# A change to a kernel

A Trainium2 kernel in raw Bass. Each change is traced through the code before it is run; then its result is given, and at the end why.

## The inputs

From the reference program:

~~~python
kernel_name = 'mk_sandwich_d1_jaxref_r4_9d0476'
~~~

The reference program's inputs, by name, type and shape:

~~~text
L0_attn_x: float32 [4, 1024, 256]
L0_attn_W_dq: float32 [64, 256]
L0_attn_W_uq: float32 [256, 64]
L0_attn_W_dkv: float32 [64, 256]
L0_attn_W_uk: float32 [256, 64]
L0_attn_W_uv: float32 [256, 64]
L0_attn_W_o: float32 [256, 256]
L0_ffn_Wg: float32 [256, 8]
L0_ffn_gamma: float32 [8, 256]
L0_ffn_beta: float32 [8, 256]
L0_ffn_W1: float32 [8, 256, 1024]
L0_ffn_b1: float32 [8, 1024]
L0_ffn_W2: float32 [8, 1024, 256]
L0_ffn_b2: float32 [8, 256]
~~~

## The kernel

This version passes the check below. Parts that the changes do not touch are left out, as marked.

~~~python
from contextlib import ExitStack
import numpy as np
import concourse.bass as bass
from concourse import mybir
F32 = mybir.dt.float32
F32R = mybir.dt.float32r
BF16 = mybir.dt.bfloat16
ALU = mybir.AluOpType
ACT = mybir.ActivationFunctionType
AX = mybir.AxisListType
P = 128
B, T, C = 4, 1024, 256
N = B * T
NH, HS, KVL = 16, 16, 64
CT = C // P
CH = 512
NCH = T // CH
TC = CH // P
TB = T // P
GH = 4
NG = NH // GH
# ... lines 22 to 25 left out
SCRATCH = "Internal"
def settle(eng, passed):
    eng.sem_inc(passed, 1)
class Store:
    def __init__(self, nc, ctx, tag):
        self.nc, self.ctx, self.tag = nc, ctx, tag
    def sb(self, name, shape, dt=F32):
        return self.ctx.enter_context(self.nc.sbuf_tensor(f"{self.tag}_{name}", shape, dt))
    def ps(self, name, shape, dt=F32):
        return self.ctx.enter_context(self.nc.psum_tensor(f"{self.tag}_{name}", shape, dt))
    def sem(self, name):
        return self.ctx.enter_context(self.nc.semaphore(f"{self.tag}_{name}"))
NSL = NG
E, F = 8, 1024
HALF_W = C * F // P
# ... lines 41 to 53 left out
def load_group(sp, d, slots, b, g):
    slot = g % NSL
# ... lines 56 to 67 left out
def project(nc, d, keep, slots):
    with ExitStack() as ctx:
# ... lines 70 to 85 left out
        rstd = s.sb("rstd", [P, 2, TC])
# ... lines 87 to 97 left out
        w_in = s.sem("w_in")
# ... lines 99 to 102 left out
        consts = s.sem("consts")
# ... lines 104 to 107 left out
        stored = [s.sem(f"stored{u}") for u in range(2)]
# ... lines 109 to 301 left out
STEPS = [(c, j, p) for c, j in BLOCKS for p in range(2)]
# ... lines 303 to 305 left out
def max_units():
    out = []
    def add(heads, pieces):
# ... lines 309 to 334 left out
def bank_jobs():
# ... lines 336 to 343 left out
    out, step, done = [[] for _ in STEPS], 0, 0
# ... lines 345 to 356 left out
def attend(nc, d, keep, slots):
    with ExitStack() as ctx:
# ... lines 359 to 368 left out
        ot = s.sb("ot", [P, CH])
        sums = s.sb("sums", [P, 2, TC, GH, VW])
# ... lines 371 to 386 stand in the diff
        bank_read = [s.sem(f"bank_read{i}") for i in range(NBK)]
        raw_in, split_hi, split_lo, split_out = (s.sem(n) for n in ("raw_in", "split_hi", "split_lo", "split_out"))
        pm_done, nh_hi, nh_done = (s.sem(n) for n in ("pm_done", "nh_hi", "nh_done"))
# ... lines 390 to 407 left out
        with nc.Block() as block:
            @block.sync
            def _(sp):
                def max_rows(g, b, n):
                    sp.wait_ge(bank_read[n % NBK], turns(b, n) + 1)
                    slot = g % NSL
                    for h in range(GH):
                        r = 64 * (h % 2) + KR
                        sp.dma_start(qg[slot][r:r + 2, h // 2, :].bitcast(F32).rearrange("k (t q) -> k t q", q=P),
                                     mt[h * 2 * TB:(h + 1) * 2 * TB, :].bitcast(F32)).then_inc(m_in[slot], 16)
# ... lines 418 to 424 left out
                def fetch_raw(expert, which):
                    if which == 0:
                        sp.dma_start(raw[:].rearrange("p (k f) -> p k f", k=CT),
                                     d["w1"][bass.ds(expert, 1)].rearrange("o (k p) f -> (o p) k f", p=P)).then_inc(raw_in, 16)
                    else:
                        sp.dma_start(raw[:].rearrange("p (k c) -> p k c", c=C),
                                     d["w2"][bass.ds(expert, 1)].rearrange("o (k p) c -> (o p) k c", p=P)).then_inc(raw_in, 16)
                def keep_split(b, g):
# ... lines 433 to 436 left out
                    sp.wait_ge(split_out, at(b, g, 32, 32))
                    if ahead(b, g, 1):
# ... lines 439 to 445 stand in the diff
                            sp.wait_ge(pv_done, at(b, g, NB, NPT))
                            load_group(sp, d, slots, b, g + 3)
# ... lines 448 to 469 stand in the diff
                    half = 1 - c
                    dst = y[:, b * NG + g + c, half * TC:(half + 1) * TC, :].rearrange("p t (h w) -> p t h w", h=GH)
# ... lines 472 to 474 left out
                    pool.tensor_tensor(dst, got[:, :, :, 0:HS], rec[:, c].unsqueeze(3).to_broadcast([P, TC, GH, HS]),
                                       ALU.mult).then_inc(y_done, 1)
                def clear(b, g, blk):
# ... lines 478 to 481 left out
                    pool.affine_select(square, square, [[0, GH], [1, P]], ALU.is_ge, 0.0, base=0,
                                       channel_multiplier=-1).then_inc(masked, 1)
                def split(b, g):
                    pool.wait_ge(raw_in, at(b, g, 16, 16))
                    for n in range(2):
                        part = slice(n * HALF_W // 2, (n + 1) * HALF_W // 2)
                        pool.tensor_copy(raw_hi[:, part], raw[:, part]).then_inc(split_hi, 1)
                    for n in range(2):
                        part = slice(n * HALF_W // 2, (n + 1) * HALF_W // 2)
# ... lines 491 to 506 left out
            def _(pe):
                pe.nop().then_inc(pv_done, NPT)
# ... lines 509 to 513 left out
                def unit(b, g, m, out):
                    heads, pieces = UNITS[m]
                    slot = g % NSL
                    if m == 0:
                        pe.wait_ge(loaded[slot], at(b, g // NSL * NSL, LOADS, NSL * LOADS + ONES))
# ... lines 519 to 544 left out
                def scores(b, g, k):
                    c, j, p = STEPS[k]
                    slot, out = g % NSL, ps_s[k % 2]
                    if k == 0:
                        pe.wait_ge(m_in[slot], at(b, g // NSL * NSL, 16, 64))
# ... lines 550 to 555 left out
                def values(b, g, blk):
                    c, j = BLOCKS[blk]
                    slot = g % NSL
                    if blk in DIAG:
                        pe.wait_ge(masked, at(b, g, len(DIAG), DIAG.index(blk) + 1))
# ... lines 561 to 588 left out
            def _(act):
                act.nop().then_inc(ex_done, 2)
                act.nop().then_inc(y_done, 2)
                def fill_mt(b, g, half, n, at_b):
                    act.wait_ge(bank_made[n % NBK], turns(at_b, n) + 1)
                    if half == 1:
                        act.nop().then_inc(bank_read[n % NBK], 1)
# ... lines 596 to 610 left out
                def body(b):
                    for g, steps in enumerate(numbered(b)[0]):
                        for k, (c, j, p) in enumerate(STEPS):
# ... lines 614 to 617 left out
                            act.activation(pt[:, blk % NPT, 2 * p:2 * p + 2, off:CH], ps_s[k % 2][:, :, off:CH],
                                           ACT.Exp, scale=HS ** -0.5).then_inc(ex_done, 1)
# ... lines 620 to 634 left out
            def _(dve):
                def unit(b, g, m, src):
                    heads, pieces = UNITS[m]
                    _, _, keys, place = pieces[0]
# ... lines 639 to 661 left out
                def job(b, g, what, n):
                    kind, more, m = what
# ... lines 664 to 683 left out
K = 2
FT = F // P
XT = 256
# ... lines 687 to 702 stand in the diff
        mv = s.sb("mv", [P, 3, TB, 2])
        veps = s.sb("veps", [P, 3, TB])
        rstd = s.sb("rstd", [P, 3, TB])
# ... lines 706 to 708 left out
        xfT = s.sb("xfT", [P, 2, CT, P])
        wg = s.sb("wg", [P, CT, E])
# ... lines 711 to 717 stand in the diff
        best = s.sb("best", [P, TB, 8])
        order = s.sb("order", [P, TB, 8], mybir.dt.uint32)
        which = s.sb("which", [P, K, TB])
        pick = s.sb("pick", [P, K, TB, E])
        taken = s.sb("taken", [P, TB, E], BF16)
        part = s.sb("part", [P, E])
        total = s.sb("total", [P, E], BF16)
        assert TILES <= 256
        efirst = s.sb("efirst", [P, E])
# ... lines 727 to 738 stand in the diff
        hit = s.sb("hit", [P, K, TB, E])
        slot_f = s.sb("slot_f", [P, K, TB])
        de = s.sb("de", [P, TILES])
# ... lines 742 to 749 left out
        ps_r = s.ps("ps_r", [P, TB, E])
        ps_n = s.ps("ps_n", [P, E])
# ... lines 752 to 757 stand in the diff
            s.sem(n) for n in ("ve_done", "yn_done", "x1_done", "xf_done", "xh_done"))
        turned, turn_kept, gated, ranked, weights_in, slots_in, gb_made = (
            s.sem(n) for n in ("turned", "turn_kept", "gated", "ranked", "weights_in", "slots_in", "gb_made"))
        exp_done, scattered, picked, owned, xf_kept, root_done = (
            s.sem(n) for n in ("exp_done", "scattered", "picked", "owned", "xf_kept", "root_done"))
        counting, counted, pad_known, padded, rows_known = (
            s.sem(n) for n in ("counting", "counted", "pad_known", "padded", "rows_known"))
        def tile(buf, b, t):
            return buf[:, bass.ds(b * TB + t, 1), :].rearrange("p o c -> p (o c)")
        def head_tile(b, t):
            return y[:, bass.ds(b * NG + 1, NG), t, :]
        def by_group(buf, t):
            return buf[:, t].rearrange("p (g w) -> p g w", g=NG)
        with nc.Block() as block:
            @block.sync
# ... lines 773 to 791 stand in the diff
                pool.memset(mhalf[:], -0.5).then_inc(consts, 1)
# ... lines 793 to 802 stand in the diff
                    settle(pool, keep["passed"])
                    pool.tensor_scalar(veps[:, n], mv[:, n, :, 1], MOE_EPS if n == 2 else LN_EPS, None, ALU.add
                                       ).then_inc(ve_done, 1)
                    pool.tensor_scalar(nmean[:, n], mv[:, n, :, 0], -1.0, None, ALU.mult).then_inc(ve_done, 1)
                    pool.wait_ge(ve_done, call * 2 + 2)
                    pool.tensor_tensor(rstd[:, n], veps[:, n], mhalf[:], ALU.pow).then_inc(root_done, 1)
                    pool.wait_ge(root_done, call + 1)
                    pool.tensor_tensor(shift[:, n], nmean[:, n], rstd[:, n], ALU.mult).then_inc(rs, 1)
                def scatter(b, first, last):
                    pool.wait_ge(slots_in, b + 1)
                    pool.wait_ge(xh_done, b + 1)
                    for n in range(first, last):
                        t, k = b * TB + n // K, n % K
                        pool.indirect_dma_start(d["xs"], bass.IndirectOffsetOnAxis(ap=slot[:, k, t:t + 1], axis=0),
                                                xh[:, t, :], None).then_inc(scattered, 16)
# ... lines 818 to 827 left out
                pool.wait_ge(scattered, 16 * K * TILES)
            @block.vector
            def _(dve):
                dve.wait_ge(consts, 3)
# ... lines 832 to 839 left out
                def residual(b):
                    dve.wait_ge(xf_in, b * 16 + 16)
                    for t in range(TB):
                        dve.wait_ge(yn_done, b * TB + t + 1)
                        dve.tensor_tensor(head_tile(b, t), tile(xf, b, t).rearrange("p (g w) -> p g w", g=NG),
                                          by_group(yn, t), ALU.add).then_inc(x1_done, 1)
                    dve.wait_ge(x1_done, b * TB + TB)
                def normalise(b, call):
                    dve.wait_ge(rs, call + 1)
                    dve.wait_ge(xf_kept, b + 1)
                    for t in range(TB):
                        dve.tensor_scalar(by_group(xb, t), head_tile(b, t), mv[:, 1, t, 0:1], rstd[:, 1, t:t + 1],
                                          ALU.subtract, ALU.mult).then_inc(xf_done, 1)
                    dve.wait_ge(xf_done, b * TB + TB)
                STEPS_B = 10
                def pick_experts(b):
                    n = 0
                    def then(ins):
                        nonlocal n
                        n += 1
                        ins.then_inc(step, 1)
                        dve.wait_ge(step, b * STEPS_B + (n + START))
# ... lines 862 to 865 left out
                    then(ins)
                    settle(dve, keep["passed"])
                    for t in range(TB):
# ... lines 869 to 874 stand in the diff
                                                which[:, k].unsqueeze(2).to_broadcast([P, TB, E]), ALU.is_equal)
                    then(ins)
                    then(dve.tensor_tensor(taken[:], pick[:, 0], pick[:, 1], ALU.add))
                    dve.nop().then_inc(picked, 1)
                    dve.wait_ge(ranked, b + 1)
                    then(dve.tensor_tensor(place[:], ps_r[:], efirst[:].unsqueeze(1).to_broadcast([P, TB, E]), ALU.add))
                    for k in range(K):
                        ins = dve.tensor_tensor(hit[:, k], pick[:, k], place[:], ALU.mult)
# ... lines 883 to 891 stand in the diff
                    dve.nop().then_inc(counting, 1)
                START = 2
# ... lines 894 to 896 left out
                def body(b):
# ... lines 898 to 900 left out
                    normalise(b, b * 3 + 1)
                    moments(2, lambda t: xb[:, t], b * 3 + 3)
# ... lines 903 to 909 stand in the diff
                with dve.Fori(1, B - 1) as b:
                    body(b)
# ... lines 912 to 916 left out
                def then(ins):
                    nonlocal n
                    n += 1
                    ins.then_inc(step, 1)
                    dve.wait_ge(step, n)
# ... lines 922 to 924 left out
                dve.nop().then_inc(pad_known, 1)
                dve.nop().then_inc(weights_in, 1)
# ... lines 927 to 931 left out
                then(dve.tensor_scalar(tiles_f[:], ps_n[:], float(XT - 1), float(XT), ALU.add, ALU.max))
                then(dve.tensor_copy(tiles_i[:], tiles_f[:]))
                then(dve.tensor_scalar(tiles_i[:], tiles_i[:], XT.bit_length() - 1, None, ALU.logical_shift_right))
                then(dve.tensor_copy(tiles_f[:], tiles_i[:]))
# ... lines 936 to 949 stand in the diff
                then(dve.tensor_reduce(edges[:], edge[:], AX.X, ALU.add))
                dve.tensor_scalar(own[:, 0], ti[:], edges[:, 0:1], None, ALU.is_ge)
                then(dve.tensor_scalar(own[:, 1], ti[:], edges[:, 1:2], None, ALU.is_lt))
                dve.tensor_tensor(own[:, 0], own[:, 0], own[:, 1], ALU.mult).then_inc(owned, 1)
# ... lines 954 to 957 left out
                dve.nop().then_inc(rows_known, 1)
# ... lines 959 to 962 left out
            def _(act):
                act.nop().then_inc(turn_kept, 2)
                act.nop().then_inc(xf_kept, 1)
# ... lines 966 to 971 left out
                def keep_batch(b, call):
                    for t in range(TB):
                        act.wait_ge(turned, b * TB + t + 1)
                        act.wait_ge(gated, b * TB + t + 1)
                        act.activation(xfT[:, t % 2], ps_x[t % 2][:], ACT.Copy).then_inc(turn_kept, 1)
# ... lines 977 to 983 stand in the diff
                    act.activation(xf[:, bass.ds(b * TB, TB), :], xb[:], ACT.Copy).then_inc(xf_kept, 1)
                norm_y(0, 0)
                with act.Fori(0, B - 1) as b:
# ... lines 987 to 989 left out
                keep_batch(B - 1, 3 * B - 1)
                act.wait_ge(weights_in, 1)
# ... lines 992 to 998 stand in the diff
                        if t < TB:
                            pe.wait_ge(xf_done, b * TB + t + 1)
# ... lines 1001 to 1018 left out
                pe.matmul(ps_n[:], ones_sq[:], total[:], start=True, stop=True).then_inc(counted, 1)
# ... lines 1020 to 1026 left out
def experts(nc, d, keep):
    with ExitStack() as ctx:
        s = Store(nc, ctx, "moe")
        ident, base, gb = keep["ident"], keep["base"], keep["gb"]
        w1 = [keep["w1_0"], [s.sb(f"w1{p}", [P, CT, F], F32R) for p in "hl"]]
# ... lines 1032 to 1038 stand in the diff
        hT = [s.sb(f"hT{p}", [P, FT, XT], F32R) for p in "hl"]
        o = s.sb("o", [P, 2, C])
        ps_x = s.ps("ps_x", [P, CT, XT])
        ps_h = [s.ps(f"ps_h{i}", [P, XT]) for i in range(4)]
        ps_o = [s.ps(f"ps_o{i}", [P, C]) for i in range(2)]
        NHB = len(ps_h)
        w_in, w_used = [keep["w_in0"], s.sem("w_in1")], s.sem("w_used")
        b_in = [s.sem(f"b_in{r}") for r in range(2)]
# ... lines 1047 to 1053 stand in the diff
                bounds = [eng.value_load(base[0:1, bass.ds(q * 2 + r, 1)], min_val=min(r, 1), max_val=NT - 1 if r == 0 else NT)
                          for r in range(3)]
                for r in range(2):
                    expert(q, r)
                    with eng.Fori(bounds[r], bounds[r + 1]) as i:
# ... lines 1059 to 1064 stand in the diff
                def tile_slots(i):
                    place = sp.value_load(keep["tile_row"][0:1, bass.ds(i, 1)], min_val=0, max_val=E * CAP // XT - 1)
                    return d["xs"][bass.ds(place * XT, XT), :].rearrange("(k p) c -> p k c", p=P)
                def fetch(slots):
                    sp.dma_start(rows[:], slots).then_inc(rows_in, 16)
# ... lines 1070 to 1114 stand in the diff
                    pe.wait_ge(xg_done, n)
                    for t in range(XT // P):
                        for k in range(CT):
# ... lines 1118 to 1120 left out
                def tile(r, i):
                    pe.wait_ge(xl_done, i + 1)
                    for f in range(FT):
                        pe.wait_ge(hf_done, i * FT + (f + 1))
                        n = 0
                        for k in range(CT):
                            for a, m in pieces:
                                ins = pe.matmul(ps_h[f % NHB][:], w1[r][a][:, k, f * P:(f + 1) * P], xT[m][:, k],
                                                start=(n == 0), stop=(n == 3 * CT - 1))
                                n += 1
                        ins.then_inc(h_made, 1)
                    turn(i + 2)
                    pe.wait_ge(o_done, i * 2 + 2)
                    for f in range(FT):
                        pe.wait_ge(hl_done, i * FT + (f + 1 + NHB))
                        for t in range(XT // P):
                            for a, m in pieces:
                                ins = pe.matmul(ps_o[t][:], hT[a][:, f, t * P:(t + 1) * P], w2[r][m][:, f],
                                                start=(f == 0 and (a, m) == pieces[0]),
                                                stop=(f == FT - 1 and (a, m) == pieces[-1]))
                    ins.then_inc(out_made, 1)
                def expert(q, r):
                    pe.wait_ge(w_in[r], q * 64 + 64)
                    settle(pe, keep["passed"])
                def leave(last):
                    pe.wait_ge(out_made, last)
                    pe.nop().then_inc(w_used, 1)
                each(pe, expert, tile, leave)
            @block.scalar
            def _(act):
                act.nop().then_inc(hf_done, NHB)
                act.nop().then_inc(xg_done, 1)
# ... lines 1153 to 1160 left out
                def tile(r, i):
                    for f in range(FT):
                        act.wait_ge(h_made, i * FT + (f + 1))
                        act.wait_ge(hl_done, i * FT + (f + 1))
                        act.activation(hf[:, f % NHB], ps_h[f % NHB][:], ACT.Relu, bias=b1[r][:, f:f + 1]).then_inc(hf_done, 1)
                    feed(bass.ds(i + 1, 1), i + 2)
                def expert(q, r):
                    act.wait_ge(b_in[r], q * 32 + 32)
                    settle(act, keep["passed"])
                each(act, expert, tile)
            @block.vector
# ... lines 1172 to 1178 stand in the diff
                feed(1)
                def tile(r, i):
                    for f in range(FT):
                        dve.wait_ge(hf_done, i * FT + (f + 1 + NHB))
                        dve.tensor_copy(hT[0][:, f], hf[:, f % NHB]).then_inc(hh_done, 1)
                        dve.wait_ge(hh_done, i * FT + (f + 1))
# ... lines 1185 to 1191 stand in the diff
                    dve.wait_ge(o_done, last * 2 + 2)
                    dve.nop().then_inc(b_used, 1)
                def expert(q, r):
                    dve.wait_ge(b_in[r], q * 32 + 32)
                    settle(dve, keep["passed"])
                each(dve, expert, tile, leave)
# ... lines 1198 to 1205 stand in the diff
        acc = s.sb("acc", [P, TILES, C])
        stats = s.sb("stats", [P, TILES, 6])
        mv = s.sb("mv", [P, TILES, 2])
        veps = s.sb("veps", [P, TILES])
        nmean = s.sb("nmean", [P, TILES])
        rstd = s.sb("rstd", [P, TILES])
        shift = s.sb("shift", [P, TILES])
        mhalf = s.sb("mhalf", [P, max(SIZES)])
        zn = s.sb("zn", [P, TILES, C])
        gathered = [s.sem(f"gathered{q}") for q in range(NQ)]
        consts, w0, w1, w2, st, ag, ve, rt, rs, zd, done, stored = (
            s.sem(n) for n in ("consts", "w0", "w1", "w2", "st", "ag", "ve", "rt", "rs", "zd", "done", "stored"))
        def part(q):
            return range(ENDS[q], ENDS[q + 1])
        with nc.Block() as block:
            @block.gpsimd
            def _(pool):
                pool.memset(mhalf[:], -0.5).then_inc(consts, 1)
                pool.wait_ge(consts, 1)
                def roots(q):
                    tiles = slice(ENDS[q], ENDS[q + 1])
                    pool.wait_ge(ag, ENDS[q + 1])
                    pool.tensor_scalar(veps[:, tiles], mv[:, tiles, 1], LN_EPS, None, ALU.add).then_inc(ve, 1)
                    pool.tensor_scalar(nmean[:, tiles], mv[:, tiles, 0], -1.0, None, ALU.mult).then_inc(ve, 1)
                    pool.wait_ge(ve, q * 2 + 2)
# ... lines 1231 to 1245 stand in the diff
                    act.activation(acc[:, t], xf[:, t], ACT.Identity, scale=wgt[:, 2, t:t + 1]).then_inc(w0, 1)
                for q in range(NQ):
                    act.wait_ge(rs, q + 1)
                    for t in part(q):
                        act.activation(zn[:, t], acc[:, t], ACT.Identity, scale=rstd[:, t:t + 1], bias=shift[:, t:t + 1]
# ... lines 1251 to 1264 stand in the diff
                                                 ).then_inc(w1, 1)
                    for t in part(q):
                        dve.wait_ge(w1, t + 1)
                        dve.scalar_tensor_tensor(acc[:, t], g[:, t, 1], wgt[:, 1, t:t + 1], acc[:, t], ALU.mult, ALU.add
                                                 ).then_inc(w2, 1)
                    for t in part(q):
                        dve.wait_ge(w2, t + 1)
                        dve.bn_stats(stats[:, t], acc[:, t]).then_inc(st, 1)
# ... lines 1273 to 1291 stand in the diff
        keep = {"ident": s.sb("ident", [P, P]), "passed": s.sem("passed"),
                "identb": s.sb("identb", [P, P], BF16), "future": s.sb("future", [P, P], BF16)}
        keep["y"] = s.sb("y", [P, B * NG + 1, TB, GH * HS])
        with ExitStack() as inner:
            slots = {part: [] for part in ("q", "k", "v", "loaded", "init")}
            add_slot(slots, Store(nc, inner, "slots"), 0)
            project(nc, d, keep, slots)
# ... lines 1299 to 1306 stand in the diff
        with ExitStack() as inner:
            w = Store(nc, inner, "weights")
            keep["w_in0"] = w.sem("in0")
# ... lines 1310 to 1314 left out
def kernel(**inputs):
# ... lines 1316 to 1320 left out
    arrays = {
# ... lines 1322 to 1324 left out
        "ident": np.eye(P, dtype=np.float32),
        "identb": np.eye(P).astype(ml_dtypes.bfloat16), "future": future.astype(ml_dtypes.bfloat16),
        "wg": w["Wg"], "before": np.triu(np.ones((P, P)), 1).astype(ml_dtypes.bfloat16),
# ... lines 1328 to 1333 stand in the diff
    nc = bacc.Bacc("TRN2", target_bir_lowering=False, num_devices=1)
    d = {}
    for name in _INS:
        arrays[name] = np.ascontiguousarray(arrays[name])
        d[name] = nc.dram_tensor(f"in_{name}", arrays[name].shape, mybir.dt.from_np(arrays[name].dtype),
                                 kind="ExternalInput").ap()
    d["qs"] = nc.dram_tensor("qs", (B, 2, NH * HS, T), F32, kind=SCRATCH).ap()
    d["ks"] = nc.dram_tensor("ks", (B, 2, NH * HS, T), F32, kind=SCRATCH).ap()
# ... lines 1342 to 1349 stand in the diff
    return r.results[0]["out_0"].reshape(B, T, C)
~~~

## The check

Each version is built for the chip and then run in the instruction-level simulator with its race detector on. The run must end, and the outputs must be finite and agree with the reference within bounds. A version can fail by a data race, a semaphore race, a deadlock, NaN or inf, wrong values, a read of memory that it has not written, or a refusal by the build. The simulator fills memory that was never written with NaN and refuses most reads of bytes that still belong to an earlier tile.

## Change 1, to the kernel above

~~~diff
--- before.py
+++ after.py
@@ -371,16 +371,13 @@
         rec = s.sb("rec", [P, 2, TC, GH])
         minus = s.sb("minus", [P, TC, GH])
         onesb = s.sb("onesb", [1, CH], BF16)
-        zeros = s.sb("zeros", [P, C])
         raw = s.sb("raw", [P, HALF_W])
         raw_hi = s.sb("raw_hi", [P, HALF_W], F32R)
-        blank_rows = NT * XT // (B * NG)
-        assert blank_rows % P == 0
         ps_s = [s.ps(f"ps_s{i}", [P, 2, CH]) for i in range(2)]
         ps_m = [s.ps(f"ps_m{i}", [P, CH]) for i in range(NBK)]
         ps_o = s.ps("ps_o", [P, CH])
         m_in = [s.sem(f"m_in{g}") for g in range(NSL)]
-        started, masked, blank = s.sem("started"), s.sem("masked"), s.sem("blank")
+        started, masked = s.sem("started"), s.sem("masked")
         st_made, ex_done, pv_done, ot_done, rec_done, y_done = (
             s.sem(n) for n in ("st_made", "ex_done", "pv_done", "ot_done", "rec_done", "y_done"))
         bank_made = [s.sem(f"bank_made{i}") for i in range(NBK)]
@@ -439,7 +436,6 @@
                         fetch_raw(b * (NG // 2) + (g + 1) // 2, (g + 1) % 2)
                 fetch_raw(0, 0)
                 max_rows(0, 0, first.index(("turn", 0, 0)))
-                sp.wait_ge(started, 2)
                 def body(b):
                     for g, steps in enumerate(numbered(b)[0]):
                         if ahead(b, g, 3):
@@ -448,22 +444,17 @@
                         if ahead(b, g, 1):
                             max_rows(g + 1, b, turn_job(steps))
                         keep_split(b, g)
-                        sp.dma_start(d["ys"][bass.ds(b * (NG * blank_rows) + g * blank_rows, blank_rows), :]
-                                     .rearrange("(p k) c -> p k c", p=P),
-                                     zeros[:].unsqueeze(1).to_broadcast([P, blank_rows // P, C])).then_inc(blank, 16)
                 with sp.Fori(0, B - 1) as b:
                     body(b)
                 body(B - 1)
-                sp.wait_ge(blank, 16 * B * NG)
             @block.gpsimd
             def _(pool):
                 pool.memset(onesb[:], 1.0).then_inc(started, 1)
-                pool.memset(zeros[:], 0.0).then_inc(started, 1)
                 pool.memset(minus[:], -1.0).then_inc(started, 1)
                 for g in range(1, NSL):
                     pool.memset(qg[g][:].bitcast(F32), 0.0).then_inc(slots["init"][g], 1)
                     pool.memset(kg[g][:].bitcast(F32), 0.0).then_inc(slots["init"][g], 1)
-                pool.wait_ge(started, 3)
+                pool.wait_ge(started, 2)
                 def divide(b, g, c, n):
                     pool.wait_ge(bank_read[n % NBK], turns(b, n) + 1)
                     pool.wait_ge(y_done, at(b, g, 2, c + 1))
@@ -687,16 +678,19 @@
 NT = K * N // XT + E
 CAP = N + XT
 MOE_EPS = 1e-6
+ROW = C + 2
 TILES = N // P
 def route(nc, d, keep):
     with ExitStack() as ctx:
         s = Store(nc, ctx, "route")
         ident = keep["ident"]
         y, xf = keep["y"], keep["xf"]
-        wgt, slot, base = keep["wgt"], keep["slot"], keep["base"]
+        wgt, base = keep["wgt"], keep["base"]
+        slot = s.sb("slot", [P, K, TILES], mybir.dt.uint32)
         gb = keep["gb"]
         w1, w2 = keep["w1_0"], keep["w2_0"]
-        xh = s.sb("xh", [P, TILES, C])
+        xh = s.sb("xh", [P, TILES, ROW])
+        home = s.sb("home", [P, TILES + 1])
         yn = s.sb("yn", [P, TB, C])
         xb = s.sb("xb", [P, TB, C])
         stats = s.sb("stats", [P, 3, TB, 6])
@@ -711,7 +705,7 @@
         before = s.sb("before", [P, P], BF16)
         ones = s.sb("ones", [P, TILES])
         ones_sq = s.sb("ones_sq", [P, P], BF16)
-        ei = s.sb("ei", [P, E])
+        ei = keep["ei"]
         ti = s.sb("ti", [E, NT + 2])
         gam = s.sb("gam", [E, 2, C])
         etile = s.sb("etile", [E, 1])
@@ -727,12 +721,7 @@
         place = s.sb("place", [P, TB, E])
         pad_f = s.sb("pad_f", [P, E])
         pad = s.sb("pad", [P, E], mybir.dt.int32)
-        zeros = s.sb("zeros", [P, C])
-        pick_all = s.sb("pick_all", [P, K, TILES, E])
-        slot_all = s.sb("slot_all", [P, K, TILES])
-        hit_all = s.sb("hit_all", [P, K, TILES, E])
-        moved = s.sb("moved", [P, K, TILES])
-        apart = s.sb("apart", [P, E])
+        zeros = s.sb("zeros", [P, ROW])
         tiles_i = s.sb("tiles_i", [P, E], mybir.dt.int32)
         tiles_f = s.sb("tiles_f", [P, E])
         base_f = s.sb("base_f", [P, E + 1])
@@ -752,6 +741,7 @@
         ps_t = s.ps("ps_t", [1, NT + 2])
         ps_b = s.ps("ps_b", [P, 2, CT, NT + 2])
         c_in, consts = s.sem("c_in"), s.sem("consts")
+        homes = s.sem("homes")
         xf_in = s.sem("xf_in")
         stat, aggr, rs, step = s.sem("stat"), s.sem("aggr"), s.sem("rs"), s.sem("step")
         ve_done, yn_done, x1_done, xf_done, xh_done = (
@@ -773,19 +763,24 @@
             def _(sp):
                 for dst, src in ((wg[:], d["wg"].rearrange("(k p) e -> p k e", p=P)), (before[:], d["before"]),
                                  (ei[:], d["ei"]), (ti[:], d["ti"]), (gam[:, 0], d["gamma"]), (gam[:, 1], d["beta"]),
-                                 (etile[:], d["etile"])):
+                                 (etile[:], d["etile"]), (home[:], d["home"])):
                     sp.dma_start(dst, src).then_inc(c_in, 16)
                 for b in range(B):
                     sp.dma_start(xf[:, b * TB:(b + 1) * TB], d["x"][b * T:(b + 1) * T, :].rearrange("(k p) c -> p k c", p=P)
                                  ).then_inc(xf_in, 16)
                     sp.wait_ge(xf_in, b * 16 + 16)
+                for which, w in enumerate((w1, w2)):
+                    for part in range(2):
+                        sp.dma_start(w[part][:].bitcast(F32).rearrange("p k f -> p (k f)"), d["ws"][0, which, part]
+                                     ).then_inc(keep["w_in0"], 16)
                 sp.wait_ge(consts, 4)
+                sp.wait_ge(homes, 2)
                 sp.wait_ge(pad_known, 1)
                 settle(sp, keep["passed"])
                 for e in range(E):
                     row = sp.value_load(pad[0:1, e:e + 1], min_val=e * CAP, max_val=e * CAP + N)
                     sp.dma_start(d["xs"][bass.ds(row, XT), :].rearrange("(k p) c -> p k c", p=P),
-                                 zeros[:].unsqueeze(1).to_broadcast([P, XT // P, C])).then_inc(padded, 16)
+                                 zeros[:].unsqueeze(1).to_broadcast([P, XT // P, ROW])).then_inc(padded, 16)
                 sp.wait_ge(padded, 16 * E)
             @block.gpsimd
             def _(pool):
@@ -793,10 +788,6 @@
                 pool.memset(ones[:], 1.0).then_inc(consts, 1)
                 pool.memset(ones_sq[:], 1.0).then_inc(consts, 1)
                 pool.memset(zeros[:], 0.0).then_inc(consts, 1)
-                for which, w in enumerate((w1, w2)):
-                    for part in range(2):
-                        pool.dma_start(w[part][:].bitcast(F32).rearrange("p k f -> p (k f)"), d["ws"][0, which, part]
-                                       ).then_inc(keep["w_in0"], 16)
                 pool.wait_ge(consts, 4)
                 def roots(n, call):
                     pool.wait_ge(aggr, call * TB + TB)
@@ -869,6 +860,7 @@
                         ins = dve.max_index(order[:, t], best[:, t], ps_g[:, t])
                     then(ins)
                     dve.tensor_tensor(de[:, bass.ds(b * TB, TB)], best[:, :, 1], best[:, :, 0], ALU.subtract)
+                    dve.tensor_copy(xh[:, bass.ds(b * TB, TB), C + 1], order[:, :, 1])
                     then(dve.tensor_copy(which[:], order[:, :, 0:K].rearrange("p t k -> p k t")))
                     for k in range(K):
                         ins = dve.tensor_tensor(pick[:, k], ei[:].unsqueeze(1).to_broadcast([P, TB, E]),
@@ -883,9 +875,6 @@
                     then(ins)
                     then(dve.tensor_reduce(slot_f[:], hit[:], AX.X, ALU.add))
                     dve.tensor_copy(slot[:, :, bass.ds(b * TB, TB)], slot_f[:]).then_inc(slots_in, 1)
-                    dve.tensor_copy(slot_all[:, :, bass.ds(b * TB, TB)], slot_f[:])
-                    for k in range(K):
-                        dve.tensor_copy(pick_all[:, k, bass.ds(b * TB, TB), :], pick[:, k])
                     then(dve.tensor_reduce(part[:], taken[:].rearrange("p t e -> p e t"), AX.X, ALU.add))
                     then(dve.tensor_tensor(total[:], total[:], part[:], ALU.add))
                     assert n == STEPS_B
@@ -903,7 +892,10 @@
                     residual(b + 1)
                     moments(1, lambda t: head_tile(b + 1, t), b * 3 + 4)
                 body(0)
-                dve.wait_ge(c_in, 16 * 7)
+                dve.wait_ge(c_in, 16 * 8)
+                dve.tensor_copy(xh[:, :, C], home[:, 0:TILES]).then_inc(homes, 1)
+                dve.wait_ge(consts, 4)
+                dve.tensor_copy(zeros[:, C:C + 1], home[:, TILES:TILES + 1]).then_inc(homes, 1)
                 dve.memset(total[:], 0.0).then_inc(step, 1)
                 dve.tensor_scalar(efirst[:], ei[:], float(CAP), None, ALU.mult).then_inc(step, 1)
                 dve.wait_ge(step, START)
@@ -936,14 +928,6 @@
                 then(dve.memset(base_f[:, 0:1], 0.0))
                 then(dve.tensor_tensor_scan(base_f[:, 1:E + 1], ones[:, 0:E], tiles_f[:], 0.0, ALU.mult, ALU.add))
                 then(dve.tensor_copy(base[:], base_f[:]))
-                then(dve.scalar_tensor_tensor(apart[:], base_f[:, 0:E], float(XT), efirst[:], ALU.mult, ALU.subtract))
-                for k in range(K):
-                    ins = dve.tensor_tensor(hit_all[:, k], pick_all[:, k], apart[:].unsqueeze(1).to_broadcast([P, TILES, E]),
-                                            ALU.mult)
-                then(ins)
-                then(dve.tensor_reduce(moved[:], hit_all[:], AX.X, ALU.add))
-                then(dve.tensor_tensor(moved[:], moved[:], slot_all[:], ALU.add))
-                then(dve.tensor_copy(keep["out_slot"][:], moved[:]))
                 for k in range(2):
                     ins = dve.tensor_tensor(edge[:, k], ident[0:E, 0:E], base_f[0:E, k:k + E], ALU.mult)
                 then(ins)
@@ -977,7 +961,7 @@
                     act.wait_ge(rs, call + 1)
                     settle(act, keep["passed"])
                     for t in range(TB):
-                        ins = act.activation(tile(xh, b, t), xb[:, t], ACT.Identity, scale=rstd[:, 2, t:t + 1],
+                        ins = act.activation(tile(xh, b, t)[:, 0:C], xb[:, t], ACT.Identity, scale=rstd[:, 2, t:t + 1],
                                              bias=shift[:, 2, t:t + 1])
                     ins.then_inc(xh_done, 1)
                     act.wait_ge(xh_done, b + 1)
@@ -992,7 +976,7 @@
                 act.activation(wgt[:, 1], de[:], ACT.Exp).then_inc(exp_done, 1)
             @block.tensor
             def _(pe):
-                pe.wait_ge(c_in, 16 * 7)
+                pe.wait_ge(c_in, 16 * 8)
                 pe.nop().then_inc(gated, 2)
                 with pe.Fori(0, B) as b:
                     for t in range(TB + 1):
@@ -1032,7 +1016,11 @@
         w2 = [keep["w2_0"], [s.sb(f"w2{p}", [P, FT, C], F32R) for p in "hl"]]
         b1 = [s.sb(f"b1{r}", [P, FT]) for r in range(2)]
         b2 = [s.sb(f"b2{r}", [P, C]) for r in range(2)]
-        rows = s.sb("rows", [P, 2, C])
+        rows = s.sb("rows", [P, 2, ROW])
+        tag = s.sb("tag", [P, 2, 2])
+        chosen = s.sb("chosen", [P, 2])
+        place = s.sb("place", [P, 2])
+        home = s.sb("home", [P, 2], mybir.dt.uint32)
         xg = s.sb("xg", [P, CT, XT])
         xT = [s.sb(f"xT{p}", [P, CT, XT], F32R) for p in "hl"]
         hf = s.sb("hf", [P, 4, XT])
@@ -1047,7 +1035,7 @@
         rows_in, turned, xg_done, xh_done, xl_done, h_made, hf_done, hh_done, hl_done, up_done, out_made, o_done, stored = (
             s.sem(n) for n in ("rows_in", "turned", "xg_done", "xh_done", "xl_done", "h_made", "hf_done", "hh_done", "hl_done",
                                "up_done", "out_made", "o_done", "stored"))
-        b_used = s.sem("b_used")
+        b_used, tagged, homed, o_free = s.sem("b_used"), s.sem("tagged"), s.sem("homed"), s.sem("o_free")
         pieces = ((0, 0), (0, 1), (1, 0))
         def each(eng, expert, tile, late=None):
             with eng.Fori(0, E // 2) as q:
@@ -1059,6 +1047,19 @@
                         tile(r, i)
                     if late:
                         late(bounds[r + 1])
+        def each_expert(eng, expert, tile, late):
+            for q in range(E // 2):
+                bounds = [eng.value_load(base[0:1, q * 2 + r:q * 2 + r + 1], min_val=q * 2 + r, max_val=NT - E + q * 2 + r)
+                          for r in range(3)]
+                for r in range(2):
+                    expert(q, r)
+                    with eng.Fori(bounds[r], bounds[r + 1]) as i:
+                        if late:
+                            tile(r, i)
+                        else:
+                            tile(q, r, i)
+                    if late:
+                        late(q, r)
         with nc.Block() as block:
             @block.sync
             def _(sp):
@@ -1070,45 +1071,68 @@
                 fetch(d["xs"][0:XT, :].rearrange("(k p) c -> p k c", p=P))
                 second = tile_slots(1)
                 sp.wait_ge(turned, 1)
+                sp.wait_ge(tagged, 1)
                 fetch(second)
-                sp.nop().then_inc(stored, 1)
+                def biases(q, r):
+                    sp.dma_start(b1[r][:], d["b1"][:, bass.ds(q * 2 + r, 1), :].rearrange("p o f -> p (o f)")
+                                 ).then_inc(b_in[r], 16)
+                    sp.dma_start(b2[r][:], d["b2"][bass.ds(q * 2 + r, 1), :].rearrange("o c -> (o c)").partition_broadcast(P)
+                                 ).then_inc(b_in[r], 16)
+                def fill(q, r):
+                    for which, w in enumerate((w1[r], w2[r])):
+                        for part in range(2):
+                            sp.dma_start(w[part][:].bitcast(F32).rearrange("p k f -> p (k f)"),
+                                         d["ws"][bass.ds(q * 2 + r, 1), which, part].rearrange("o p f -> (o p) f")
+                                         ).then_inc(w_in[r], 16)
+                    biases(q, r)
+                biases(0, 0)
+                fill(0, 1)
                 def tile(r, i):
                     ahead = tile_slots(i + 2)
                     sp.wait_ge(turned, i + 2)
+                    sp.wait_ge(tagged, i + 2)
                     fetch(ahead)
-                    sp.wait_ge(o_done, i * 2 + 4)
-                    sp.dma_start(d["ys"][bass.ds(i * XT, XT), :].rearrange("(k p) c -> p k c", p=P), o[:]
-                                 ).then_inc(stored, 16)
-                each(sp, lambda q, r: None, tile)
+                def leave(q, r):
+                    if q + 1 < E // 2:
+                        sp.wait_ge(w_used, q * 2 + r + 1)
+                        sp.wait_ge(b_used, q * 2 + r + 1)
+                        fill(q + 1, r)
+                each_expert(sp, lambda q, r: None, tile, leave)
                 total = sp.value_load(base[0:1, E:E + 1], min_val=1, max_val=NT)
-                sp.wait_ge(stored, total * 16 + 1)
-                settle(sp, keep["passed"])
                 sp.wait_ge(rows_in, total * 16 + 32)
                 settle(sp, keep["passed"])
             @block.gpsimd
             def _(pool):
-                def biases(q, r):
-                    pool.dma_start(b1[r][:], d["b1"][:, bass.ds(q * 2 + r, 1), :].rearrange("p o f -> p (o f)")
-                                   ).then_inc(b_in[r], 16)
-                    pool.dma_start(b2[r][:], d["b2"][bass.ds(q * 2 + r, 1), :].rearrange("o c -> (o c)").partition_broadcast(P)
-                                   ).then_inc(b_in[r], 16)
-                def fill(q, r):
-                    pool.wait_ge(w_used, q * 2 + r + 1)
-                    pool.wait_ge(b_used, q * 2 + r + 1)
-                    for which, w in enumerate((w1[r], w2[r])):
-                        for part in range(2):
-                            pool.dma_start(w[part][:].bitcast(F32).rearrange("p k f -> p (k f)"),
-                                           d["ws"][bass.ds(q * 2 + r, 1), which, part].rearrange("o p f -> (o p) f")
-                                           ).then_inc(w_in[r], 16)
-                    biases(q, r)
-                biases(0, 0)
-                fill(0, 1)
-                with pool.Fori(1, E // 2) as q:
-                    for r in range(2):
-                        fill(q, r)
+                def read_tag(n):
+                    pool.wait_ge(rows_in, n * 16)
+                    settle(pool, keep["passed"])
+                    pool.tensor_copy(tag[:], rows[:, :, C:ROW]).then_inc(tagged, 1)
+                read_tag(1)
+                def tile(q, r, i):
+                    pool.wait_ge(tagged, i + 1)
+                    settle(pool, keep["passed"])
+                    pool.tensor_scalar(chosen[:], tag[:, :, 1], keep["ei"][:, q * 2 + r:q * 2 + r + 1], None, ALU.is_equal
+                                       ).then_inc(homed, 1)
+                    pool.wait_ge(homed, i * 3 + 1)
+                    settle(pool, keep["passed"])
+                    pool.tensor_tensor(place[:], chosen[:], tag[:, :, 0], ALU.add).then_inc(homed, 1)
+                    pool.wait_ge(homed, i * 3 + 2)
+                    settle(pool, keep["passed"])
+                    pool.tensor_copy(home[:], place[:]).then_inc(homed, 1)
+                    pool.wait_ge(homed, i * 3 + 3)
+                    settle(pool, keep["passed"])
+                    read_tag(i + 2)
+                    pool.wait_ge(o_done, i * 2 + 4)
+                    settle(pool, keep["passed"])
+                    for t in range(XT // P):
+                        pool.indirect_dma_start(d["ys"], bass.IndirectOffsetOnAxis(ap=home[:, t:t + 1], axis=0),
+                                                o[:, t], None).then_inc(stored, 16)
+                    pool.wait_ge(stored, i * 32 + 32)
+                    settle(pool, keep["passed"])
+                    pool.nop().then_inc(o_free, 1)
+                each_expert(pool, lambda q, r: None, tile, None)
             @block.tensor
             def _(pe):
-                pe.nop().then_inc(w_used, 2)
                 pe.nop().then_inc(up_done, 1)
                 def turn(n):
                     pe.wait_ge(rows_in, n * 16)
@@ -1172,7 +1196,7 @@
             def _(dve):
                 dve.nop().then_inc(hl_done, NHB)
                 dve.nop().then_inc(o_done, 2)
-                dve.nop().then_inc(b_used, 2)
+                dve.nop().then_inc(o_free, 1)
                 def feed(n):
                     dve.wait_ge(xh_done, n)
                     dve.tensor_tensor(xT[1][:], xg[:], xT[0][:], ALU.subtract).then_inc(xl_done, 1)
@@ -1185,7 +1209,7 @@
                         dve.tensor_tensor(hT[1][:, f], hf[:, f % NHB], hT[0][:, f], ALU.subtract).then_inc(hl_done, 1)
                     feed(i + 2)
                     dve.wait_ge(out_made, i + 1)
-                    dve.wait_ge(stored, i * 16 + 1)
+                    dve.wait_ge(o_free, i + 1)
                     for t in range(XT // P):
                         dve.tensor_tensor(o[:, t], ps_o[t][:], b2[r][:], ALU.add).then_inc(o_done, 1)
                 def leave(last):
@@ -1198,8 +1222,8 @@
 def combine(nc, d, keep):
     with ExitStack() as ctx:
         s = Store(nc, ctx, "comb")
-        y, xf, wgt, slot = keep["y"], keep["xf"], keep["wgt"], keep["out_slot"]
-        SIZES = (8, 8, 6, 6, 4)
+        y, xf, wgt = keep["y"], keep["xf"], keep["wgt"]
+        SIZES = (4, 8, 8, 8, 4)
         NQ, ENDS = len(SIZES), [sum(SIZES[:q]) for q in range(len(SIZES) + 1)]
         assert ENDS[-1] == TILES
         g = s.sb("g", [P, TILES, K, C])
@@ -1231,15 +1255,17 @@
                     pool.tensor_tensor(rstd[:, tiles], veps[:, tiles], mhalf[:, 0:SIZES[q]], ALU.pow).then_inc(rt, 1)
                     pool.wait_ge(rt, q + 1)
                     pool.tensor_tensor(shift[:, tiles], nmean[:, tiles], rstd[:, tiles], ALU.mult).then_inc(rs, 1)
+                def attention(q):
+                    for t in part(q):
+                        pool.wait_ge(zd, t + 1)
+                        z = zn[:, t].rearrange("p (g w) -> p g w", g=NG)
+                        b = t // TB
+                        pool.tensor_tensor(z, z, y[:, b * NG + 1:(b + 1) * NG + 1, t % TB, :], ALU.add).then_inc(done, 1)
                 for q in range(NQ):
-                    for t in part(q):
-                        for k in range(K):
-                            pool.indirect_dma_start(g[:, t, k], None, d["ys"],
-                                                    bass.IndirectOffsetOnAxis(ap=slot[:, k, t:t + 1], axis=0)
-                                                    ).then_inc(gathered[q], 16)
+                    roots(q)
                     if q > 0:
-                        roots(q - 1)
-                roots(NQ - 1)
+                        attention(q - 1)
+                attention(NQ - 1)
             @block.scalar
             def _(act):
                 for t in range(TILES):
@@ -1251,14 +1277,8 @@
                                        ).then_inc(zd, 1)
             @block.vector
             def _(dve):
-                def attention(q):
-                    for t in part(q):
-                        dve.wait_ge(zd, t + 1)
-                        z = zn[:, t].rearrange("p (g w) -> p g w", g=NG)
-                        b = t // TB
-                        dve.tensor_tensor(z, z, y[:, b * NG + 1:(b + 1) * NG + 1, t % TB, :], ALU.add).then_inc(done, 1)
                 for q in range(NQ):
-                    dve.wait_ge(gathered[q], 16 * K * SIZES[q])
+                    dve.wait_ge(gathered[q], 16)
                     for t in part(q):
                         dve.wait_ge(w0, t + 1)
                         dve.scalar_tensor_tensor(acc[:, t], g[:, t, 0], wgt[:, 0, t:t + 1], acc[:, t], ALU.mult, ALU.add
@@ -1273,19 +1293,19 @@
                     for t in part(q):
                         dve.wait_ge(st, t + 1)
                         dve.bn_aggr(mv[:, t], stats[:, t]).then_inc(ag, 1)
-                    if q > 1:
-                        attention(q - 2)
-                for q in range(NQ - 2, NQ):
-                    attention(q)
             @block.sync
             def _(sp):
+                for q in range(NQ):
+                    sp.dma_start(g[:, ENDS[q]:ENDS[q + 1]].rearrange("p t k c -> p t (k c)"),
+                                 d["ys"][ENDS[q] * P * K:ENDS[q + 1] * P * K, :].rearrange("(t p k) c -> p t (k c)", p=P, k=K)
+                                 ).then_inc(gathered[q], 16)
                 for q in range(NQ):
                     sp.wait_ge(done, ENDS[q + 1])
                     sp.dma_start(d["out"][ENDS[q] * P:ENDS[q + 1] * P, :].rearrange("(k p) c -> p k c", p=P),
                                  zn[:, ENDS[q]:ENDS[q + 1]]).then_inc(stored, 16)
                 sp.wait_ge(stored, 16 * NQ)
 _INS = ["x", "wz", "wdq", "wuqT", "wuq", "wuk", "wuv", "woT", "ident", "identb", "future",
-        "wg", "before", "ei", "ti", "etile", "gamma", "beta", "w1", "w2", "b1", "b2"]
+        "wg", "before", "ei", "ti", "etile", "home", "gamma", "beta", "w1", "w2", "b1", "b2"]
 def build(nc, d):
     with ExitStack() as ctx:
         s = Store(nc, ctx, "keep")
@@ -1299,8 +1319,7 @@
             attend(nc, d, keep, slots)
         keep["xf"] = s.sb("xf", [P, TILES, C])
         keep["wgt"] = s.sb("wgt", [P, 3, TILES])
-        keep["slot"] = s.sb("slot", [P, K, TILES], mybir.dt.uint32)
-        keep["out_slot"] = s.sb("out_slot", [P, K, TILES], mybir.dt.uint32)
+        keep["ei"] = s.sb("ei", [P, E])
         keep["base"] = s.sb("base", [P, E + 1], mybir.dt.int32)
         keep["tile_row"] = s.sb("tile_row", [1, NT + 2], mybir.dt.int32)
         keep["gb"] = s.sb("gb", [P, 2, CT, NT + 2])
@@ -1328,6 +1347,8 @@
         "ei": np.tile(np.arange(E, dtype=np.float32), (P, 1)),
         "ti": np.tile(np.arange(NT + 2, dtype=np.float32), (E, 1)),
         "etile": (np.arange(E, dtype=np.float32) * (CAP // XT)).reshape(E, 1),
+        "home": np.concatenate([K * np.arange(N).reshape(TILES, P).T, K * (N + np.arange(P)).reshape(P, 1)],
+                               axis=1).astype(np.float32),
         "gamma": w["gamma"], "beta": w["beta"], "w1": w["W1"], "w2": w["W2"],
         "b1": w["b1"].reshape(E, FT, P).transpose(2, 0, 1), "b2": w["b2"],
     }
@@ -1342,8 +1363,8 @@
     d["vs"] = nc.dram_tensor("vs", (B * NG, P, TB, GH * VW), F32, kind=SCRATCH).ap()
     d["ws"] = nc.dram_tensor("ws", (E, 2, 2, P, HALF_W), F32, kind=SCRATCH).ap()
     d["rows01"] = nc.dram_tensor("rows01", (2, 2, 2, T), F32, kind=SCRATCH).ap()
-    d["xs"] = nc.dram_tensor("xs", (E * CAP, C), F32, kind=SCRATCH).ap()
-    d["ys"] = nc.dram_tensor("ys", (NT * XT, C), F32, kind=SCRATCH).ap()
+    d["xs"] = nc.dram_tensor("xs", (E * CAP, ROW), F32, kind=SCRATCH).ap()
+    d["ys"] = nc.dram_tensor("ys", (K * (N + P), C), F32, kind=SCRATCH).ap()
     d["out"] = nc.dram_tensor("out_0", (N, C), F32, kind="ExternalOutput").ap()
     build(nc, d)
     r = run_bass_kernel_spmd(nc, [{f"in_{name}": arrays[name] for name in _INS}], core_ids=[0])
~~~

### Trace

1. Hunks in order.
- attend: `zeros`, `blank_rows`, semaphore `blank`, the blanking DMA into `ys` and `sp.wait_ge(started, 2)` go. Pool's wait on `started` falls from 3 to 2.
- route allocations: `ROW = C + 2`. `slot` is local, `xh` and `zeros` widen to 258, `home` is [P, 33], `ei` moves to `keep`, the `*_all` buffers go, semaphore `homes` is new.
- route SP: an eighth constant DMA, expert 0 weights moved from Pool, `wait_ge(homes, 2)`, pad rows of width ROW.
- route DVE: writes `xh` columns C+1 and C and `zeros[:, C]`. The `out_slot` computation goes. `c_in` waits become 128.
- route ACT writes `xh[..., 0:C]`. PE waits for 128.
- experts: `rows` widens; new `tag`, `chosen`, `place`, `home`, `tagged`, `homed`, `o_free`, `each_expert`. Fills move to SP, the store becomes a Pool scatter, preloads of `w_used` and `b_used` go.
- combine: new SIZES, a plain gather on SP, `attention` moved to Pool.
- host: the `home` array, `xs` of width ROW, `ys` of K*(N+P) rows.

2. `started` in attend. Pool now increments twice (`onesb`, `minus`) and waits for 2, which matches. Previously `onesb` gave 1, `zeros` 2 and `minus` 3. A wait for 1 elsewhere still means `onesb`. A wait for 3 on another engine would never be met. The PE, ACT and DVE preambles are left out, so that cannot be tested.

3. `xh[:, :, C]` against the scatter. DVE writes it after `body(0)` and `wait_ge(c_in, 128)`. The scatter of batch 0 waits `slots_in >= 1`, incremented by a DVE copy inside `pick_experts`. That function waits `step` at `b * STEPS_B + n + START` and reads `efirst`, both of which are set after this write, so the first `pick_experts` follows it. Column C+1 is written in `pick_experts(b)` ahead of several `then` waits and the `slots_in` increment. Both tag columns precede the scatter in DVE order. ACT writes columns 0:C only, disjoint bytes. The new copy reads `order`, whose `max_index` is closed by `then(ins)`.

4. `zeros[:, C:C+1]`. Pool's memset is the fourth `consts` increment, DVE waits `consts >= 4` before overwriting, and SP waits `homes >= 2` before the pad DMAs. A pad row carries home `K*(N+p)`-style values: `zeros[p, C] = 8192 + 2p`, and `zeros[p, C+1] = 0.0`.

5. Destination index. `place = tag0 + (tag1 == e)`. Token n has home 2n; its first choice has `order[1] != e` and lands at 2n, its second at 2n+1. The gather reads `(t p k)`, row `(t*128+p)*2+k`, with `home[p, t] = 2*(t*128+p)`. These agree, and every row below 8192 is written once. Pad rows land at 8192+2p (plus 1 for expert 0), at most 8447, inside 8448 rows.

6. Can two scatters write one row? The pad DMA writes XT rows from `row`, index `(k p)`, so `xs` row `row + k*128 + p` holds home 8192+2p. In a tile, scatter t covers tile rows t*128..t*128+127. Let the last tile of an expert hold v valid rows, with `row` at the expert's count. Pad offset j = tile row − v, and home follows j mod 128.
- Within one DMA: 128 consecutive offsets are distinct mod 128, so indices are unique.
- Across t = 0 and t = 1: if v ≥ 128, only t = 1 holds pads and nothing repeats. If v < 128 (v = 0 with a count that is a nonzero multiple of 256 gives a full tile instead), t = 0 holds j = 0..127−v and t = 1 holds j = 128−v..255−v. Offsets j and j+128 both occur for j ≤ 127−v. With v = 40: tile row 40 (t = 0, partition 40) and tile row 168 (t = 1, partition 40) both go to `ys` row 8192.

7. Is that pair ordered? The loop is `for t in range(XT // P): pool.indirect_dma_start(d["ys"], ... home[:, t:t + 1] ..., o[:, t], None).then_inc(stored, 16)`, with `pool.wait_ge(stored, i * 32 + 32)` only after both. The Trainium skill, "DMA: Bandwidth & Descriptors", states that two DMAs through one engine or queue are not ordered, and that only a wait on the first one's completion orders them. Two writes to the same DRAM rows are therefore in flight together: a write-write race on `ys` rows 8192 and up. The values are equal and never read, so outputs are unaffected, but nothing orders the accesses. It needs one expert whose count mod 256 lies in 1..127. The counts depend on data. With eight experts at about one half each, all eight avoiding it has a chance near 1 in 250. Across tiles the wait on `stored` closes it.

8. `tag` and `rows`. `read_tag(1)` waits `rows_in >= 16`, giving `tagged` = 1. SP refetches after `turned >= 1` and `tagged >= 1`. Tile 0: wait `tagged >= 1`, `homed` 1, 2, 3, then `read_tag(2)` at `rows_in >= 32` overwrites `tag` after both its readers completed. SP's fetch of tile 2 waits `tagged >= 2`. Last tile, i = total−1: `read_tag(total+1)` needs 16*total+16; SP issues total+2 fetches. That look-ahead tag is copied and never used. One fetch is in flight at a time.

9. `home`, `o`, `o_free`. `home` is rewritten in tile i+1 after `stored >= 32i+32`. `o_done` starts at 2, so `i*2+4` marks both adds of tile i. `o_free` starts at 1; DVE tile 0 passes, tile 1 needs 2, which Pool gives after the scatter of tile 0 lands. PE's `turn(i+2)` needs fetch i+2 counted at `rows_in`, which needs `tagged >= i+1`, given in Pool tile i−1 before its `o_done` wait. No cycle forms.

10. Weights. Without preloads, `w_used` and `b_used` reach e+1 when expert e leaves. `leave(q, r)` waits `2q+r+1` and refills slot r with expert 2q+r+2, after the last use of that slot. `w_in[r]` gains 64 and `b_in[r]` 32 per fill, matching `q*64+64` and `q*32+32`. SP runs `leave` after its loop for that expert, having already fetched two tiles ahead, so PE can finish expert e. The weight DMAs view F32R as F32 on the destination side, and `ws` is F32, so SP performs no cast.

11. `each_expert` bounds. Each expert has at least one tile through `ALU.max` with XT, so `base[e] >= e` and `base[e] <= 40 − 8 + e`; for e = 8 that is 8..40. The calls fit the two signatures: SP passes `leave` and `tile(r, i)`, Pool passes `None` and `tile(q, r, i)`. Unrolling gives twelve `value_load` calls per engine. The Trainium skill does not say whether the registers suffice.

12. combine. SIZES sums to 32 and `mhalf` is 8 wide. One DMA per q matches `gathered[q] >= 16`. Pool order is roots(0), roots(1), attention(0), and so on. `attention(q-1)` waits `zd`, produced by ACT after `rs >= q`, already given. All `zn` and `y` operands are SBUF, legal for GpSimd. The final scatter completes inside experts at Pool's last `stored` wait.

13. Weighing. Counts, shapes and indices agree in steps 3 to 5 and 8 to 12. Step 2 and the register question rest on unprinted matter. The one fault that the printed lines show is step 7: both scatters of a tile with fewer than 128 valid rows write the same pad rows of `ys` with no wait between them. It is nearly certain to occur for some expert, and the race detector is forecast to report it in `experts`.

Verdict before the run: it fails with a data race (chance of passing: 35 in 100).

### Result

The version failed with a data race.

~~~text
RaceCondition: Single-core race (core 0)
WRITE(ys) without proper synchronization with prior op WRITE(ys) that updates moe_stored to 144, but this WRITE only waited on moe_stored >= 128. Both are SDMA packets (numbered per (queue, engine) ring, over the whole run, in the order their producers registered them): prior is packet #80 on SWDGE queue 0 (qPoolDynamic) engine 10; current is packet #81 on SWDGE queue 0 (qPoolDynamic) engine 10: same ring (engine 10), but no packet from #80 up to (not including) #81 carries DMB or WB, and a bit on the later packet itself orders nothing before it. Remedy: DMB or WB on the earlier packet (or one [cut]
Prior Instruction I-8274 :  PL DMACopy out=[dt.float32@ys_set:[[256, 8448], [1, 256]]] in=[dt.float32@moe_o_set:[[512, 128], [1, 256]], dt.uint32@moe_home_set:[[2, 128], [1, 1]], R[Pool_last_index_8272]] queue=qPoolDynamic mode=Copy oob_is_err=True cce_op=AluOpType.bypass single_packet=False ant_dge_precooked=False  update:S[moe_stored]+=16
Current Instruction I-8277 :  PL DMACopy out=[dt.float32@ys_set:[[256, 8448], [1, 256]]] in=[dt.float32@moe_o_set+256:[[512, 128], [1, 256]], dt.uint32@moe_home_set+1:[[2, 128], [1, 1]], R[Pool_last_index_8275]] queue=qPoolDynamic mode=Copy oob_is_err=True cce_op=AluOpType.bypass single_packet=False ant_dge_precooked=False  update:S[moe_stored]+=16
~~~

## Trying a fix

Step 7 found it. I-8274 is scatter `t = 0` of tile `i = 4`, raising `moe_stored` to 144; I-8277 is `t = 1`, covered only by tile 3's wait for 128. Each later scatter needs the earlier one's full count, so the wait moves into the loop.

~~~diff
--- before.py
+++ after.py
@@ -1128,6 +1128,6 @@
                         pool.indirect_dma_start(d["ys"], bass.IndirectOffsetOnAxis(ap=home[:, t:t + 1], axis=0),
                                                 o[:, t], None).then_inc(stored, 16)
-                    pool.wait_ge(stored, i * 32 + 32)
-                    settle(pool, keep["passed"])
+                        pool.wait_ge(stored, i * 32 + (t * 16 + 16))
+                        settle(pool, keep["passed"])
                     pool.nop().then_inc(o_free, 1)
                 each_expert(pool, lambda q, r: None, tile, None)
~~~

Tile i now waits for i * 32 + 16 after its first scatter and i * 32 + 32 after its second, so no two writes of `ys` are in flight together, and within one scatter the rows are distinct. `o_free` still follows both, and no other engine waits on `stored` in `experts`, so no new deadlock appears. The remaining risk is a fault later in the run, in the experts after tile 4 or in `combine`, which the first message hid. Chance of passing: 83 in 100.

The patched version passed the check.

The run confirms that the race on `ys` is gone and that no second fault stood behind it in the check; the patched version was not run on a chip. The patch cures the fault, since the second scatter now starts only after the first has landed. It gives up the overlap of the two scatters in every tile, also in tiles whose two halves share no row. The printed code shows another place to mend: `zeros` is broadcast over `XT // P`, so each of its 128 home values is written to two pad rows. With XT distinct home values for the pad rows, and `ys` grown from K * (N + P) to K * (N + XT) rows, the two scatters of a tile would share no row.

## Why change 1 failed

Before the change, each tile was stored with one plain DMA to its own block, `d["ys"][bass.ds(i * XT, XT), :]`, so pad rows of a tile could not meet. The change sends them to rows that travel with the data.

The deciding rule is in the Trainium skill, "DMA: Bandwidth & Descriptors": a DMA on the same queue is not ordered behind an earlier one's write, and the completion wait is what supplies that order.

By the code, the gather reads only rows below 8192, so the output on a chip would be unharmed (not run).

The trace in hindsight. The forecast was right. Steps 6 and 7 decided it, by the real cause.

Step 7, "needs one expert whose count mod 256 lies in 1..127", is too narrow: a count of 0 also collides, since `ALU.max` gives it one all-pad tile. Step 11, "twelve `value_load` calls per engine", holds for Pool; SP has 22 in `experts` (12 bounds, 8 + 1 `tile_slots`, `total`).

Step 6 assumed that `pad`, whose computation is left out, points just past the expert's valid rows; steps 2 and 3 also rested on left-out lines. The failing run built and reached `experts`, and the patched version passed, which settles the doubts on `started` and on registers. The trace named no second fault, and the patched version showed none.

To carry over. When a gather is replaced by indirect scatters whose indices travel with the rows, list the destinations of the padding rows too. Indices must be distinct across all scatters issued between two completion waits or explicit drains, not just within one DMA; where two scatters share a row, a completion wait that covers the earlier one or an explicit drain on Pool has to stand between them.
